# A change to a kernel

A Trainium2 kernel in raw Bass. Each change is traced through the code before it is run; then its result is given, and at the end why.

## The inputs

From the reference program:

~~~python
kernel_name = 'mk_adaln_d2_jaxref_r8_d8c63c'
~~~

The reference program's inputs, by name, type and shape:

~~~text
L0_attn_x: float32 [16, 256, 128]
L0_attn_Wattn: float32 [128, 384]
L0_attn_battn: float32 [384]
L0_attn_Wproj: float32 [128, 128]
L0_attn_bproj: float32 [128]
L0_attn_embk: float32 [128, 8]
L0_attn_embv: float32 [128, 8]
L0_ffn_gate_w: float32 [128, 8]
L0_ffn_c_fc: float32 [8, 128, 512]
L0_ffn_fc_bias: float32 [8, 1, 512]
L0_ffn_c_proj: float32 [8, 512, 128]
L0_ffn_proj_bias: float32 [8, 1, 128]
L0_c: float32 [16, 128]
L0_wmod: float32 [128, 768]
L1_attn_wq: float32 [128, 128]
L1_attn_bq: float32 [128]
L1_attn_wk: float32 [128, 128]
L1_attn_bk: float32 [128]
L1_attn_wv: float32 [128, 128]
L1_attn_bv: float32 [128]
L1_attn_wo: float32 [128, 128]
L1_attn_bo: float32 [128]
L1_attn_wi1: float32 [64, 128]
L1_attn_bi1: float32 [64]
L1_attn_wi2: float32 [1, 64]
L1_attn_bi2: float32 [1]
L1_ffn_Wr: float32 [128, 8]
L1_ffn_br: float32 [8]
L1_ffn_Wi: float32 [8, 128, 512]
L1_ffn_bi: float32 [8, 512]
L1_ffn_Wg: float32 [8, 128, 512]
L1_ffn_bg: float32 [8, 512]
L1_ffn_Wo: float32 [8, 512, 128]
L1_ffn_bo: float32 [8, 128]
L1_ffn_gamma: float32 [8, 128]
L1_ffn_beta: float32 [8, 128]
L1_c: float32 [16, 128]
L1_wmod: float32 [128, 768]
~~~

## The kernel

This version passes the check below. Parts that the changes do not touch are left out, as marked.

~~~python
from contextlib import ExitStack
import concourse.bass as bass
from concourse import mybir
ALU = mybir.AluOpType
ACT = mybir.ActivationFunctionType
AX = mybir.AxisListType
F32 = mybir.dt.float32
I32 = mybir.dt.int32
U32 = mybir.dt.uint32
P = 128
B, T, C, H = 16, 256, 128, 16
HD = C // H
NTOK = B * T
NT = NTOK // P
CH = 512
NCH = NTOK // CH
# ... lines 17 to 24 left out
E = 8
def view(ap, offset, dims):
    return bass.AP(ap.tensor, ap.offset + offset, [list(ap.ap[0])] + dims)
# ... lines 28 to 31 left out
def phase_semaphore(nc, k, name):
# ... lines 33 to 47 left out
def norm_phase(nc, k, name, layer, which, beside, r=None):
    shift_i, scale_i = 3 * which, 3 * which + 1
    with ExitStack() as ctx:
        def sb(n, s, dt=F32):
            return ctx.enter_context(nc.sbuf_tensor(n + name, s, dt))
        def sem(n):
            return phase_semaphore(nc, k, n + name)
        stats = sb("stats", [P, NT, 6])
        moments = sb("moments", [P, NT, 2])
        std, rstd, shift = sb("std", [P, NT]), sb("rstd", [P, NT]), sb("shift", [P, NT])
# ... lines 58 to 67 left out
        block = ctx.enter_context(nc.Block())
# ... lines 69 to 103 left out
        def _(dve):
            for n in range(NCH + 1):
                if n < NCH:
                    dve.wait_ge(turned, n + 1)
                    for j in range(4):
                        m = dve.bn_stats(stats[:, 4 * n + j, :], ps_in[:, n % 3, j * P:(j + 1) * P])
                    m.then_inc(stats_ready, 1)
                    dve.wait_ge(stats_ready, n + 1)
                    dve.nop(nofuse=True)
                    for j in range(4):
                        m = dve.bn_aggr(moments[:, 4 * n + j, :], stats[:, 4 * n + j, :])
                    m.then_inc(var_ready, 1)
                if n >= 1:
                    c = n - 1
                    dve.wait_ge(std_ready, c + 1)
                    dve.reciprocal(rstd[:, 4 * c:4 * c + 4], std[:, 4 * c:4 * c + 4]).then_inc(rstd_ready, 1)
                    dve.wait_ge(rstd_ready, c + 1)
                    if c % 2:
                        dve.scalar_tensor_tensor(out=shift[:, 4 * c:4 * c + 4], in0=moments[:, 4 * c:4 * c + 4, 0], scalar=-1.0,
                                                 in1=rstd[:, 4 * c:4 * c + 4], op0=ALU.mult, op1=ALU.mult).then_inc(shift_ready, 1)
                        continue
                    wait(dve, back, c - 2)
                    for j in range(4):
                        t = 4 * c + j
                        m = dve.tensor_scalar(normed[:, c % 3, j * P:(j + 1) * P], ps_in[:, c % 3, j * P:(j + 1) * P],
                                              moments[:, t, 0:1], rstd[:, t:t + 1], ALU.subtract, ALU.mult)
                    m.then_inc(norm_dve, 1)
        @block.scalar
        def _(act):
# ... lines 133 to 159 left out
            if r:
                act.wait_ge(logit_ready, NCH)
                act.activation(r.logits[:, :, :], ps_logit[:, 0:NT * E].rearrange("p (t e) -> p t e", e=E),
# ... lines 163 to 172 left out
def spread(sp, a, b, paced=None):
    for z in range(2):
        for t in range(TB):
# ... lines 176 to 178 left out
            sp.dma_start(a.q_spread[at:at + HD, b % 2, :, :],
                         bass.AP(a.q_dram.tensor, 64 * z * NTOK + b * T, [[NTOK, HD], [HD * NTOK, 8], [1, T]])
# ... lines 181 to 190 left out
def open_phase(nc, d, k, a):
    with ExitStack() as ctx:
        def sb(n, s, dt=F32):
            return ctx.enter_context(nc.sbuf_tensor(n, s, dt))
        def sem(n):
            return phase_semaphore(nc, k, n)
        x_rows = sb("x_rows", [P, NT, C])
# ... lines 198 to 203 left out
        stats = sb("stats0", [P, NT, 6])
        moments = sb("moments0", [P, NT, 2])
        std, rstd, shift = sb("std0", [P, NT]), sb("rstd0", [P, NT]), sb("shift0", [P, NT])
# ... lines 207 to 214 left out
        x_in = [sem(f"x_in{i}") for i in range(NCH)]
# ... lines 216 to 226 left out
        block = ctx.enter_context(nc.Block())
        @block.sync
        def _(sp):
            def rows(n):
                sp.dma_start(x_rows[:, 4 * n:4 * n + 4, :],
                             d["x"].rearrange("(n p) c -> p n c", p=P)[:, 4 * n:4 * n + 4, :]).then_inc(x_in[n], 16)
# ... lines 233 to 241 left out
            sp.dma_start(bv[:, :], bass.AP(d["L0_attn_battn"].tensor, 2 * C, [[0, P], [1, C]])).then_inc(w_in, 16)
            sp.dma_start(a.far[:, 0:1], bass.AP(d["L0_attn_embk"].tensor, (NREL - 1) * HD, [[0, H], [1, HD], [1, 1]]),
# ... lines 244 to 249 left out
            for line, emb in ((a.ek_line, d["L0_attn_embk"]), (a.ev_line, d["L0_attn_embv"])):
                sp.dma_start(line[0:NREL, :], bass.AP(emb.tensor, 0, [[0, NREL], [1, HD]])).then_inc(line_out, 16)
                sp.dma_start(line[NREL:2 * NREL, :], emb[:, :]).then_inc(line_out, 16)
                sp.dma_start(line[2 * NREL:REL_W, :],
                             bass.AP(emb.tensor, (NREL - 1) * HD, [[0, REL_W - 2 * NREL], [1, HD]])).then_inc(line_out, 16)
            sp.wait_ge(line_out, 16 * 6)
            for line, skew in ((a.ek_line, a.ek_skew), (a.ev_line, a.ev_skew)):
                sp.dma_start(bass.AP(skew.tensor, 0, [[SKEW_W + HD, P], [1, SKEW_W]]),
                             bass.AP(line.tensor, 0, [[0, P], [1, SKEW_W]])).then_inc(skew_out, 16)
# ... lines 259 to 263 left out
            sp.dma_start(ek_wide[:, :], bass.AP(a.ek_skew.tensor, NREL * HD,
                                                [[SKEW_W, P], [1, (T + 2 * TB) * HD]])).then_inc(table_in, 16)
            sp.dma_start(a.ev[:, :], bass.AP(a.ev_skew.tensor, NREL * HD, [[SKEW_W, P], [1, T * HD]])).then_inc(table_in, 16)
# ... lines 267 to 317 left out
        def _(pe):
            def rows_in(n):
                pe.wait_ge(x_in[n], 16)
# ... lines 321 to 343 left out
            rows_in(0)
# ... lines 345 to 348 left out
            rows_in(1)
# ... lines 350 to 357 left out
            for i in range(NCH + 2):
                if 2 <= i < NCH:
                    rows_in(i)
# ... lines 361 to 410 left out
        def _(dve):
            step = Chain(dve, dve_step)
            def chunk_stats(n):
                dve.wait_ge(x_in[n], 16)
# ... lines 415 to 481 left out
def rel_attention_phase(nc, k, a):
    with ExitStack() as ctx:
        def sb(n, s, dt=F32):
            return ctx.enter_context(nc.sbuf_tensor(n, s, dt))
        def sem(n):
            return phase_semaphore(nc, k, n)
# ... lines 488 to 502 left out
        y_done, inv_copied, y_ready, projd, gated, added = (sem(n) for n in ("y_done", "inv_copied", "y_ready", "projd", "gated", "added"))
        summed, inv_ready, inv_spread, inv_turned = (sem(n) for n in ("summed", "inv_ready", "inv_spread", "inv_turned"))
        block = ctx.enter_context(nc.Block())
        PAIRS = NP * B
        STEPS = PAIRS + NP + 1
        def exists(m):
            return 0 <= m < PAIRS
# ... lines 510 to 515 left out
        def store(m, ch):
            return 0 if m % NP < 2 else 1 + ch
# ... lines 518 to 526 left out
        def _(sp):
            for b in range(2, B):
                if b % 2 == 0:
                    sp.wait_ge(a.q_out[b // 2], 16)
                sp.wait_ge(a.rel_ready, b - 1)
                spread(sp, a, b, score)
        @block.gpsimd
        def _(pool):
# ... lines 535 to 540 left out
            def add(b):
                pool.wait_ge(gated, b + 1)
# ... lines 543 to 565 left out
        def _(pe):
# ... lines 567 to 600 left out
            def rel_values(m):
# ... lines 602 to 604 left out
                for w in range(4):
                    for ch in range(len(chunks(m))):
                        for g in range(4):
                            u = 2 * (w % 2) + g // 2
                            t0 = PAIR * j + 16 * w + 4 * g - P * ch
                            x = pe.matmul(ps_r[rows(g), 64 * w:64 * (w + 1)], a.ev[:, HD * t0:HD * (t0 + 4)],
                                          view(probT[:, store(m, ch), 0, (2 * j + w // 2) % 4, :], u * QUADRANT + 4 * (g % 2),
# ... lines 612 to 614 left out
            def values(b, half):
                pe.wait_ge(copied, turns(NP * b + 2 * half + 2))
                pe.wait_ge(v_ready, b + 1)
                if half == 0:
                    wait(pe, gated, b)
# ... lines 620 to 641 left out
            def project(b):
                pe.wait_ge(y_ready, b + 1)
                pe.matmul(ps_y[:, 0, :], a.wproj[:, :], y_T[:, b % 2, :], start=True, stop=True).then_inc(projd, 1)
            for m in range(STEPS):
                b, j = place(m)
                tail = 1 <= b <= B
                if exists(m):
                    scores(m)
                if j == 0:
                    if b >= 2:
                        fold(b - 2, (3,))
                    if exists(m - 1):
# ... lines 654 to 657 left out
                elif j == 1:
                    if tail:
                        values(b - 1, 0)
                    if exists(m - 1):
                        turn(m - 1, 0)
                        turn(m - 1, 1)
                elif j == 2:
                    if exists(m - 1):
# ... lines 666 to 669 left out
                else:
                    if exists(m - 1):
# ... lines 672 to 674 left out
                    if exists(m - 1):
# ... lines 676 to 678 left out
                if exists(m - 1):
                    rel_values(m - 1)
        @block.vector
        def _(dve):
# ... lines 683 to 706 left out
            def normalize(b):
# ... lines 708 to 711 left out
                dve.tensor_tensor(y_T[:, b % 2, :], ps_y[:, 0, :], inv_y[:, :], ALU.mult).then_inc(y_ready, 1)
            dve.memset(probT[:, 0, :, :, :], 0.0)
            dve.memset(probT[:, 2, :, :, :], 0.0).then_inc(low_clear, 1)
            for m in range(STEPS):
                b, j = place(m)
                if exists(m - 2):
                    mask(m - 2)
                if exists(m):
# ... lines 720 to 722 left out
                if exists(m - 1):
# ... lines 724 to 727 left out
        def _(act):
            def exp(m):
                act.wait_ge(subbed, m + 1)
                p_ = split(prob[:, m % 2, 0, :], m)
                act.activation(p_, p_, ACT.Exp).then_inc(expd, 1)
            def copy(m, s):
                j = m % NP
                t = turns(m) + s * len(chunks(m))
                for ch, ks in chunks(m):
                    act.wait_ge(turned, t + 1)
                    act.activation(probT[0:ks, store(m, ch), :, (2 * j + s) % 4, :],
                                   ps_t[0:ks, t % 2, :].rearrange("p (g c) -> p g c", g=GROUPS), ACT.Copy).then_inc(copied, 1)
                    t += 1
            def gate(b):
                act.wait_ge(projd, b + 1)
                wait(act, added, b - 1)
                act.activation(upd[:, b % 2, :], ps_y[:, 0, :], ACT.Identity, scale=k.mod[:, 0, 2, b:b + 1],
                               bias=a.gate_bias[:, b:b + 1]).then_inc(gated, 1)
            act.wait_ge(low_clear, 1)
            for m in range(STEPS):
                b, j = place(m)
                if exists(m - 1):
                    copy(m - 1, 0)
                    copy(m - 1, 1)
                if exists(m):
                    exp(m)
                if j == 0 and b >= 2:
                    gate(b - 2)
KEPT = max(1, int(T * 0.3))
def sparse_loads(sp, d, a):
# ... lines 758 to 766 left out
    sp.dma_start(a.bi2[:, :], bass.AP(d["L1_attn_bi2"].tensor, 0, [[0, P], [1, 1]]),
                 allow_slow_non_contiguous=True).then_inc(a.w_in, 16)
    for i, name in enumerate(("bk", "bv")):
        sp.dma_start(a.bkv[:, i * C:(i + 1) * C],
                     bass.AP(d["L1_attn_" + name].tensor, 0, [[0, P], [1, C]])).then_inc(a.w_in, 16)
    sp.wait_ge(a.w_in, 16 * 12)
TINY = 2.0 ** -126
def middle_phase(nc, k, r, a):
    with ExitStack() as ctx:
        def sb(n, s, dt=F32):
            return ctx.enter_context(nc.sbuf_tensor(n, s, dt))
        def sem(n):
            return phase_semaphore(nc, k, n)
# ... lines 780 to 782 left out
        before = sb("before", [P, 2, T])
        got, rows_in = r.got, r.rows_in
        part = sb("part", [P, 3, 4, C])
        both = sb("both", [P, 2, 4, C])
        stats = sb("stats1", [P, NT, 6])
        moments = sb("moments1", [P, NT, 2])
        std, rstd, shift = sb("std1", [P, NT]), sb("rstd1", [P, NT]), sb("shift1", [P, NT])
# ... lines 790 to 793 left out
        imp_col = sb("imp_col", [P, NT])
# ... lines 795 to 803 left out
        turned, stats_ready, var_ready, std_ready = sem("turned_m"), sem("stats_ready_m"), sem("var_ready_m"), sem("std_ready_m")
        rstd_ready, shift_ready, norm_done = sem("rstd_ready_m"), sem("shift_ready_m"), sem("norm_done_m")
        back, h_ready, const_ready = sem("back_m"), sem("h_ready_m"), sem("const_ready_m")
        w_turned, w_copied, wi2_ready, pool_step = sem("w_turned1"), sem("w_copied1"), sem("wi2_ready"), sem("pool_step_m")
        q_ready, kv_ready, hid_ready, imp_ready = sem("q_ready1"), sem("kv_ready1"), sem("hid_ready1"), sem("imp_ready1")
        q_copied, kv_copied, hid_copied, imp_copied = sem("q_copied1"), sem("kv_copied1"), sem("hid_copied1"), sem("imp_copied1")
        col_turned, col_ready, ranked, bq_ready = sem("col_turned"), sem("col_ready"), sem("ranked"), sem("bq_ready")
        block = ctx.enter_context(nc.Block())
# ... lines 812 to 824 stand in the diff
            step(pool.memset(a.head_mask[:, :], 1.0))
            for p in range(4):
                m = a.head_mask[4 * HD * p:4 * HD * (p + 1), :]
                step(pool.affine_select(out=m, in_=m, compare_op=ALU.is_ge, fill=0.0, base=0,
                                        pattern=[[-HD, 4]], channel_multiplier=1))
                step(pool.affine_select(out=m, in_=m, compare_op=ALU.is_ge, fill=0.0, base=HD - 1,
# ... lines 831 to 836 stand in the diff
                pe.wait_ge(both_ready, 4 * (n + 1))
                wait(pe, added, n)
                for j in range(4):
                    m = pe.transpose(ps_c[:, j * P:(j + 1) * P], both[:, n % 2, j, :], k.ident[:, :])
                m.then_inc(combined, 1)
            def to_rows(n):
                pe.wait_ge(added, n + 1)
                wait(pe, norm_done, n - 1)
# ... lines 845 to 892 left out
                    columns(i - 4)
                if chunk(i - 3):
                    keys_values(i - 3, 0)
                    importance(i - 3)
                if chunk(i):
                    combine(i)
                if chunk(i - 3):
                    keys_values(i - 3, 1)
# ... lines 901 to 907 stand in the diff
                    act.activation(part[:, n % 3, j, :], got[:, 0, t, :], ACT.Copy, scale=r.weight[:, t:t + 1]).then_inc(part_ready, 1)
            def deviation(n):
                act.wait_ge(var_ready, n + 1)
                act.activation(std[:, 4 * n:4 * n + 4], moments[:, 4 * n:4 * n + 4, 1], ACT.Sqrt,
                               bias=k.eps[:, 0:1]).then_inc(std_ready, 1)
            def normalize(n):
                act.wait_ge(shift_ready, n + 1)
                wait(act, back, n - 1)
# ... lines 916 to 960 left out
        def _(dve):
# ... lines 962 to 979 left out
            def weigh(n):
                wait(dve, combined, n - 1)
                for j in range(4):
                    t = 4 * n + j
                    dve.wait_ge(part_ready, t + 1)
                    dve.scalar_tensor_tensor(out=both[:, n % 2, j, :], in0=got[:, 1, t, :], scalar=r.weight[:, NT + t:NT + t + 1],
# ... lines 986 to 998 left out
            def rank(n):
                dve.wait_ge(col_turned, n + 1)
                if n == 0:
                    dve.wait_ge(const_ready, 1)
# ... lines 1003 to 1032 left out
def sparse_attention_phase(nc, k, a):
    with ExitStack() as ctx:
        def sb(n, s, dt=F32):
            return ctx.enter_context(nc.sbuf_tensor(n, s, dt))
        def sem(n):
            return phase_semaphore(nc, k, n)
# ... lines 1039 to 1051 left out
        selected, gathered, k_ready, v_ready = sem("selected"), sem("gathered"), sem("k_ready4"), sem("v_ready4")
        score, maxed, subbed, expd, summed = (sem(n) for n in ("score1", "maxed1", "subbed1", "expd1", "summed1"))
        turned, copied, inv_ready, inv_spread = (sem(n) for n in ("turned1", "copied1", "inv_ready1", "inv_spread1"))
        y_done, inv_copied, y_ready, projd = (sem(n) for n in ("y_done1", "inv_copied1", "y_ready1", "projd1"))
        gated, added, cleared = sem("gated1"), sem("added1"), sem("cleared1")
        block = ctx.enter_context(nc.Block())
        k_at, v_at = 0, P
        ROUNDS = 2 * B
        def exists(m):
            return 0 <= m < ROUNDS
# ... lines 1062 to 1064 left out
        def _(pe):
            def gather(b):
# ... lines 1067 to 1075 left out
                m.then_inc(gathered, 1)
# ... lines 1077 to 1092 left out
            def values(b, heads):
                pe.wait_ge(copied, 8 * (b + 1))
                pe.wait_ge(v_ready, b + 1)
                wait(pe, gated, b)
# ... lines 1097 to 1105 left out
            def project(b):
                pe.wait_ge(y_ready, b + 1)
                pe.matmul(ps_y[:, 0, :], a.wo_T[:, :], y_T[:, b % 2, :], start=True, stop=True).then_inc(projd, 1)
            gather(0)
            for m in range(ROUNDS + 3):
                b, u = m // 2, m % 2
                if exists(m):
# ... lines 1113 to 1115 left out
                if exists(m - 1):
# ... lines 1117 to 1119 left out
                if exists(m - 1):
# ... lines 1121 to 1127 left out
        def _(dve):
            def spread(b):
                dve.wait_ge(gathered, b + 1)
# ... lines 1131 to 1147 left out
            def normalize(b):
                dve.wait_ge(inv_copied, b + 1)
                dve.tensor_tensor(y_T[:, b % 2, :], ps_y[:, 0, :], inv_y[:, :], ALU.mult).then_inc(y_ready, 1)
            spread(0)
            for m in range(ROUNDS + 3):
                b, u = m // 2, m % 2
                if exists(m):
# ... lines 1155 to 1157 left out
                if exists(m - 1):
# ... lines 1159 to 1164 left out
        def _(act):
# ... lines 1166 to 1183 left out
            def gate(b):
                act.wait_ge(projd, b + 1)
                wait(act, added, b - 1)
                act.activation(upd[:, b % 2, :], ps_y[:, 0, :], ACT.Identity, scale=k.mod[:, 1, 2, b:b + 1],
                               bias=a.gate_bias[:, b:b + 1]).then_inc(gated, 1)
            act.wait_ge(cleared, 1)
            split_values(0)
            for m in range(ROUNDS + 3):
# ... lines 1192 to 1194 left out
                if exists(m - 1):
                    copy(m - 1, (0, 1))
                    copy(m - 1, (2, 3))
                if exists(m):
# ... lines 1199 to 1204 left out
        def _(pool):
            def choose(b):
                wait(pool, gathered, b - 1)
                for ch in range(2):
                    m = pool.tensor_scalar(select[:, b % 2, ch, :], a.places[:, :], a.rank[:, 2 * b + ch:2 * b + ch + 1], None,
                                           ALU.is_equal)
                m.then_inc(selected, 1)
            def widen(b):
                pool.wait_ge(inv_ready, b + 1)
                wait(pool, y_done, b - 1)
                pool.tensor_copy(inv_wide[:, b % 2, :, :, :].rearrange("p u h e -> p (u h) e"),
                                 view(row_inv[:, b % 2, 0, :], 0, [[1, 2 * H], [0, HD]])).then_inc(inv_spread, 1)
            def add(b):
                pool.wait_ge(gated, b + 1)
                xs = k.xT[:, b * T:(b + 1) * T]
                pool.tensor_tensor(xs, xs, upd[:, b % 2, :], ALU.add).then_inc(added, 1)
            choose(0)
            pool.memset(v_diag[:, :, :, :], 0.0).then_inc(cleared, 1)
            choose(1)
            for b in range(B + 2):
                if b >= 1 and b + 1 < B:
                    choose(b + 1)
                if 1 <= b <= B:
                    widen(b - 1)
                if b >= 2:
                    add(b - 2)
TOPK = 2
FF = 4 * C
FK = FF // P
CAPACITY = int(1.25 * NTOK * TOPK / E)
XS = 2 * P
MAXH = NTOK // P
SC = NTOK * TOPK // P + E - 1
PAIR_TILES = (SC - E) // 2
XTILES = PAIR_TILES + SC - 2 * PAIR_TILES
def halves(j):
    return 2 if j < PAIR_TILES else 1
def first_half(j):
    return 2 * min(j, PAIR_TILES) + max(j - PAIR_TILES, 0)
KT = TOPK * NT
def route_tables(nc, k, r, name, gate_w, gate_b, weights):
    r.w_in, r.const_ready, pool_step = (phase_semaphore(nc, k, n + name) for n in ("w_in", "const_ready", "pool_step"))
# ... lines 1247 to 1249 left out
    def beside(block):
        @block.sync
        def _(sp):
            sp.dma_start(r.w[:, :], gate_w).then_inc(r.w_in, 16)
            if gate_b is not None:
                sp.dma_start(r.bias[:, :], bass.AP(gate_b.tensor, 0, [[0, P], [1, E]])).then_inc(r.w_in, 16)
            for f, (_, b) in enumerate(weights.fc):
                sp.dma_start(r.fc_biases[:, :, f, :], b.rearrange("e (p f) -> p e f", p=P)).then_inc(r.tables_in, 16)
            for i, t in enumerate(weights.rows):
                sp.dma_start(r.out_rows[:, i, :, :], bass.AP(t.tensor, 0, [[0, P], [1, E * C]])).then_inc(r.tables_in, 16)
            for n in range(NCH):
                sp.wait_ge(r.rows_copied, n + 1)
                sp.dma_start(k.h_dram.rearrange("(n p) c -> p n c", p=P)[:, 4 * n:4 * n + 4, :],
                             r.rows[:, 4 * n:4 * n + 4, :]).then_inc(r.h_stored, 16)
        @block.gpsimd
        def _(pool):
            step = Chain(pool, pool_step)
            def count(out, pattern, base=0, channel_multiplier=0):
                step(pool.iota(out, pattern, base=base, channel_multiplier=channel_multiplier,
                               allow_small_or_imprecise_dtypes=True))
            step(pool.memset(r.earlier[:, :], 1.0))
            step(pool.affine_select(out=r.earlier[:, :], in_=r.earlier[:, :], compare_op=ALU.is_gt, fill=0.0, base=0,
                                    pattern=[[1, P]], channel_multiplier=-1))
            count(r.prio[:, :], [[-1, E]], base=E)
            count(r.steps[:, :, :], [[0, E], [P, MAXH]])
            count(r.lane[:, :], [[1, P]])
            count(r.column[:, :], [[1, SC]])
            count(r.choice_id[:, :], [[P, KT]], base=1, channel_multiplier=1)
            count(r.slot_id[:, :], [[P, SC]], base=TOPK * NTOK + 1, channel_multiplier=1)
            count(r.tile_no[:, 0:PAIR_TILES, :], [[2, PAIR_TILES], [0, E]])
            count(r.tile_no[:, PAIR_TILES:XTILES, :], [[1, XTILES - PAIR_TILES], [0, E]], base=2 * PAIR_TILES)
            pool.sem_inc(r.const_ready, 1)
    return beside
def route_phase(nc, k, r, name, biased, capacity):
    with ExitStack() as ctx:
        def sb(n, s, dt=F32):
            return ctx.enter_context(nc.sbuf_tensor(n + name, s, dt))
        def sem(n):
            return phase_semaphore(nc, k, n + name)
        logit = r.logits
        hit = sb("hit", [P, TOPK, NT, E])
        eq = sb("eq", [P, NT, E])
        top = sb("top", [P, TOPK, NT])
        best = sb("best", [P, NT])
        gap = sb("gap", [P, NT])
        total = sb("total", [P, KT, E])
        upto = sb("upto", [P, KT, E])
        rank = sb("rank_e", [P, KT, E])
        ranked = sb("ranked_e", [P, KT, E])
        keep = sb("keep", [P, KT])
        need = sb("need", [P, E])
        pairs_i, odd_i = sb("pairs_i", [P, E], I32), sb("odd_i", [P, E], I32)
        pairs, odd = sb("pairs", [P, E]), sb("odd", [P, E])
        past, past_odd = sb("past", [P, E]), sb("past_odd", [P, E])
        bound, top_half = sb("bound", [P, E]), sb("top_half", [P, 1])
        start, last = sb("start", [P, E]), sb("last", [P, E])
        late = sb("late", [P, KT, E])
        past_all = sb("past_all", [P, XTILES])
# ... lines 1308 to 1314 stand in the diff
        owner = sb("owner", [P, SC])
        token_f, second, free = sb("token_f", [P, SC]), sb("second", [P, SC]), sb("free", [P, SC])
        ps = ctx.enter_context(nc.psum_tensor("ps_route" + name, [P, 3, CH], F32))
        bias, prio, earlier, steps, tile_no = r.bias, r.prio, r.earlier, r.steps, r.tile_no
        lane, column, choice_id, slot_id = r.lane, r.column, r.choice_id, r.slot_id
        dve_step = sem("dve_step")
        gap_ready, exp_ready, hit_ready, prefix_ready = sem("gap_ready"), sem("exp_ready"), sem("hit_ready"), sem("prefix_ready")
        slot_ready = sem("slot_ready")
        lane_ready, column_ready, placed = sem("lane_ready"), sem("column_ready"), sem("placed")
        block = ctx.enter_context(nc.Block())
        @block.sync
        def _(sp):
            sp.wait_ge(r.h_stored, 16 * NCH)
        @block.gpsimd
        def _(pool):
            pool.wait_ge(slot_ready, 1)
            for n in range(0, KT, 2):
                wait(pool, placed, n - 7)
                pool.tensor_scalar(column_hit[:, n % 8, :], column[:, :], part_f[:, 0, n:n + 1], choice_id[:, n:n + 1],
                                   ALU.is_equal, ALU.mult).then_inc(column_ready, 1)
        @block.tensor
        def _(pe):
            pe.wait_ge(r.const_ready, 1)
            pe.wait_ge(hit_ready, 1)
            h = hit[:, :, :, :].rearrange("p c t e -> p (c t e)")
            pe.matmul(ps[:, 0, :], earlier[:, :], h, start=True, stop=True)
            pe.matmul(ps[:, 1, :], k.ones[:, :], h, start=True, stop=True).then_inc(prefix_ready, 1)
            for n in range(KT):
                pe.wait_ge(lane_ready, n + 1)
                if n % 2 == 0:
                    pe.wait_ge(column_ready, n // 2 + 1)
                pe.matmul(ps[:, 2, 0:SC], lane_hit[:, n % 8, :], column_hit[:, n % 8, :], start=n == 0,
                          stop=n == KT - 1).then_inc(placed, 1)
        @block.scalar
        def _(act):
            act.wait_ge(gap_ready, 1)
            act.activation(gap[:, :], gap[:, :], ACT.Exp).then_inc(exp_ready, 1)
        @block.vector
        def _(dve):
            step = Chain(dve, dve_step)
            def over_e(v, n=NT):
                return view(v, 0, [[1, n], [0, E]])
            def for_all(v, n=NT):
                return view(v, 0, [[0, n], [1, E]])
            dve.wait_ge(r.logits_ready, 1)
            dve.wait_ge(r.const_ready, 1)
# ... lines 1361 to 1363 left out
            for c in range(TOPK):
# ... lines 1365 to 1377 left out
            for e in range(E):
                m = dve.tensor_tensor_scan(view(upto[:, :, :], e, [[E, KT]]), k.ones[:, 0:KT],
                                           view(total[:, :, :], e, [[E, KT]]), 0.0, ALU.mult, ALU.add)
# ... lines 1381 to 1383 left out
            step(dve.tensor_tensor(more[:, :, :], view(upto[:, KT - 1, :], 0, [[1, E], [0, MAXH]]), steps[:, :, :], ALU.is_gt))
# ... lines 1385 to 1403 left out
            step(dve.tensor_tensor(late[:, :, :], rank[:, :, :], for_all(bound[:, :], KT), ALU.is_ge))
            step(dve.tensor_tensor(late[:, :, :], late[:, :, :], for_all(last[:, :], KT), ALU.mult))
            step(dve.tensor_tensor(rank[:, :, :], rank[:, :, :], for_all(start[:, :], KT), ALU.add))
            step(dve.tensor_tensor(rank[:, :, :], rank[:, :, :], late[:, :, :], ALU.add))
            step(dve.tensor_tensor(ranked[:, :, :], rank[:, :, :], hits, ALU.mult))
            step(dve.tensor_reduce(slot[:, :], ranked[:, :, :], AX.X, ALU.add))
            step(dve.tensor_copy(slot_i[:, :], slot[:, :]))
            step(dve.tensor_scalar(part_i[:, 0, :], slot_i[:, :], P.bit_length() - 1, None, ALU.logical_shift_right))
            step(dve.tensor_scalar(part_i[:, 1, :], slot_i[:, :], P - 1, None, ALU.bitwise_and))
            step(dve.tensor_copy(part_f[:, :, :], part_i[:, :, :]))
            dve.sem_inc(slot_ready, 1)
            for n in range(KT):
# ... lines 1416 to 1422 left out
            reached = view(late[:, 0, :], 0, [[E, XTILES], [1, E]])
            step(dve.tensor_scalar(past_all[:, :], view(at, 0, [[E, XTILES]]), top_half[:, 0:1], -float(E), ALU.is_ge, ALU.mult))
            step(dve.tensor_tensor(reached, at, for_all(past[:, :], XTILES), ALU.is_ge))
            step(dve.tensor_tensor(at, at, for_all(past_odd[:, :], XTILES), ALU.is_ge))
# ... lines 1427 to 1432 left out
            step(dve.reciprocal(r.weight[:, 0:NT], best[:, :]))
            step(dve.tensor_tensor(r.weight[:, NT:KT], r.weight[:, 0:NT], gap[:, :], ALU.mult))
# ... lines 1435 to 1437 left out
            dve.wait_ge(placed, KT)
            step(dve.tensor_copy(owner[:, :], ps[:, 2, 0:SC]))
# ... lines 1440 to 1447 left out
UNROLL = 4
LEAD = 2
def choice_rows(sp, k, r, n):
    for c in range(TOPK):
        first = c * NT + 4 * n
        sp.dma_start(r.got[:, c, 4 * n:4 * n + 4, :],
                     k.y_dram.rearrange("(n p) c -> p n c", p=P)[:, first:first + 4, :]).then_inc(r.rows_in[n], 16)
def expert_phase(nc, k, r, name, weights, gated, ahead):
# ... lines 1456 to 1458 left out
    with ExitStack() as ctx:
        def sb(n, s, dt=F32):
            return ctx.enter_context(nc.sbuf_tensor(n + name, s, dt))
        def sem(n):
            return phase_semaphore(nc, k, n + name)
        fc = sb("fc", [P, UNROLL, nf, FF])
        proj = sb("proj", [P, UNROLL, FK, C])
        fc_bias = sb("fc_bias", [P, UNROLL, nf * FK])
        fc_biases, out_rows, tables_in = r.fc_biases, r.out_rows, r.tables_in
        x_rows = sb("x_rows", [P, UNROLL, 2, C])
        x_T = sb("x_T", [P, 2, XS])
        act1 = sb("act1", [P, 2, FK, XS])
        act2 = sb("act2", [P, 2, FK, XS]) if gated else None
        y = sb("y", [P, UNROLL, 2, C])
# ... lines 1473 to 1475 left out
        if gated:
# ... lines 1477 to 1485 left out
        w_in = [sem(f"w_in{i}_") for i in range(UNROLL)]
        x_in = [sem(f"x_in{i}_") for i in range(UNROLL)]
        x_turned, x_copied, fc_ready, act_ready = sem("x_turned"), sem("x_copied"), sem("fc_ready"), sem("act_ready")
        g_ready, out_ready, out_read, y_ready = sem("g_ready"), sem("out_ready"), sem("out_read"), sem("y_ready")
        stored = [sem(f"stored{i}_") for i in range(UNROLL)]
        block = ctx.enter_context(nc.Block())
        def exists(j):
            return 0 <= j < XTILES
# ... lines 1494 to 1520 stand in the diff
                slot, w = n % UNROLL, P * halves(n)
                pe.wait_ge(w_in[slot], 16 * nw * count(n))
                pe.wait_ge(x_copied, n + 1)
                for g in range(2):
                    for l in range(nf):
                        wait(pe, act_ready, 2 * nf * (n - 1) + g * nf + l + 1)
                        for f in (2 * g, 2 * g + 1):
                            m = pe.matmul(ps_h[:, l, g, f % 2, 0:w], fc[:, slot, l, f:FF:FK], x_T[:, slot % 2, 0:w],
                                          start=True, stop=True)
# ... lines 1530 to 1536 stand in the diff
                m.then_inc(x_turned, 1)
            def second_layer(j):
                s = j % UNROLL
                pe.wait_ge(g_ready if gated else act_ready, 2 * j + 2)
                wait(pe, out_read if gated else y_ready, j - 1)
                for h in range(halves(j)):
                    for f in range(FK):
# ... lines 1544 to 1546 left out
            for j in range(-2, XTILES):
                if exists(j + 1):
                    first_layer(j + 1)
                if exists(j + 2):
                    turn(j + 2)
                if exists(j):
                    second_layer(j)
        @block.scalar
        def _(act):
            for n in range(-1, XTILES + 1):
                if exists(n):
                    slot, w = n % UNROLL, P * halves(n)
                    for g in range(2):
                        for l in range(nf):
                            act.wait_ge(fc_ready, 2 * nf * n + g * nf + l + 1)
                            wait(act, out_ready, n - 1)
                            out = (act1, act2)[l]
                            for f in (2 * g, 2 * g + 1):
                                m = act.activation(out[:, slot % 2, f, 0:w], ps_h[:, l, g, f % 2, 0:w],
                                                   ACT.Tanh if l else ACT.Gelu, scale=0.5 if l else 1.0,
                                                   bias=fc_bias[:, slot, l * FK + f:l * FK + f + 1])
                            m.then_inc(act_ready, 1)
                n = n + 1
                if exists(n):
                    act.wait_ge(x_turned, n + 1)
                    wait(act, fc_ready, 2 * nf * (n - 1))
                    act.activation(x_T[:, n % 2, 0:P * halves(n)], ps_x[:, 0:P * halves(n)], ACT.Copy).then_inc(x_copied, 1)
        @block.vector
        def _(dve):
            dve.wait_ge(tables_in, 16 * (nf + nr))
            if gated:
                dve.tensor_scalar(fc_biases[:, :, 1, :], fc_biases[:, :, 1, :], 0.5, None, ALU.mult).then_inc(halved, 1)
            def gate(n, g):
                slot, w = n % 2, P * halves(n)
                dve.wait_ge(act_ready, 4 * n + 2 * g + 2)
                a1 = act1[:, slot, 2 * g:2 * g + 2, 0:w]
                dve.scalar_tensor_tensor(out=a1, in0=act2[:, slot, 2 * g:2 * g + 2, 0:w], scalar=1.0, in1=a1,
                                         op0=ALU.add, op1=ALU.mult).then_inc(g_ready, 1)
            def rows(j):
                e = dve.value_load(r.expert[0:1, bass.ds(j, 1)], min_val=0, max_val=E - 1)
                return [view(out_rows[:, i, bass.ds(e, 1), :], 0, [[1, C]]) for i in range(nr)]
            def each(row, j):
                return view(row, 0, [[0, halves(j)], [1, C]])
            def y_free(j):
                wait(dve, stored[j % UNROLL], 16 * moved(j - UNROLL))
                dve.nop(nofuse=True)
            def finish(j):
                s = j % UNROLL
# ... lines 1595 to 1597 left out
                dve.tensor_tensor(y[:, s, 0:halves(j), :], ps_o[:, s % 2, 0:P * halves(j)].rearrange("p (h c) -> p h c", c=C),
                                  each(out_b, j), ALU.add).then_inc(y_ready, 1)
            def residual(j, out_b):
                s = j % UNROLL
                n = halves(j)
# ... lines 1603 to 1618 left out
            def normalize(j, gamma, beta):
                s = j % UNROLL
                dve.wait_ge(inv_ready, j + 1)
                y_free(j)
                for h in range(halves(j)):
# ... lines 1624 to 1627 left out
                for h in range(halves(j)):
                    m = dve.scalar_tensor_tensor(out=y[:, s, h, :], in0=y[:, s, h, :], scalar=inv_std[:, s % 2, h:h + 1],
                                                 in1=beta, op0=ALU.mult, op1=ALU.add)
                m.then_inc(y_ready, 1)
            for j in range(-1, XTILES):
                if gated:
                    if exists(j):
                        out_b, gamma, beta = rows(j)
                    if exists(j + 1):
                        gate(j + 1, 0)
                    if exists(j):
                        residual(j, out_b)
                    if exists(j + 1):
                        gate(j + 1, 1)
                    if exists(j):
                        normalize(j, gamma, beta)
                elif exists(j):
                    finish(j)
        @block.gpsimd
        def _(pool):
            if gated:
                pool.memset(exponent[:, :], -0.5).then_inc(exponent_ready, 1)
                pool.wait_ge(exponent_ready, 1)
            def gather(j):
                slot = j % UNROLL
                for h in range(halves(j)):
                    c = first_half(j) + h
                    pool.indirect_dma_start(out=x_rows[:, slot, h, :], out_offset=None, in_=k.h_dram,
                                            in_offset=bass.IndirectOffsetOnAxis(ap=r.token[:, c:c + 1], axis=0)).then_inc(x_in[slot], 16)
            def scatter(j):
                slot = j % UNROLL
                pool.wait_ge(y_ready, j + 1)
                pool.nop(nofuse=True)
                for h in range(halves(j)):
                    c = first_half(j) + h
                    pool.indirect_dma_start(out=k.y_dram, out_offset=bass.IndirectOffsetOnAxis(ap=r.dest[:, c:c + 1], axis=0),
                                            in_=y[:, slot, h, :], in_offset=None).then_inc(stored[slot], 16)
# ... lines 1665 to 1671 stand in the diff
                    pool.tensor_tensor(inv_std[:, j % 2, 0:halves(j)], moments[:, j % 2, 0:halves(j), 1], exponent[:, 0:halves(j)], ALU.pow).then_inc(inv_ready, 1)
                if exists(j + UNROLL):
                    pool.wait_ge(x_turned, j + 1)
                    if gated:
                        pool.wait_ge(out_read, j + 1)
                    pool.nop(nofuse=True)
                    gather(j + UNROLL)
def final_phase(nc, d, k, r):
    with ExitStack() as ctx:
        def sb(n, s, dt=F32):
            return ctx.enter_context(nc.sbuf_tensor(n, s, dt))
        def sem(n):
            return phase_semaphore(nc, k, n)
        got, rows_in = r.got, r.rows_in
        part = sb("part_f", [P, 3, 4, C])
        both = sb("both_f", [P, 2, 4, C])
# ... lines 1688 to 1691 left out
        turned, copied, stored = sem("turned_f"), sem("copied_f"), sem("stored_f")
        block = ctx.enter_context(nc.Block())
# ... lines 1694 to 1696 left out
        def _(pe):
            def combine(n):
                pe.wait_ge(both_ready, 4 * (n + 1))
                wait(pe, added, n - 1)
                for j in range(4):
                    m = pe.transpose(ps_c[:, n % 2, j * P:(j + 1) * P], both[:, n % 2, j, :], k.ident[:, :])
                m.then_inc(combined, 1)
            def to_rows(n):
                pe.wait_ge(added, n + 1)
                wait(pe, copied, n - 1)
                for j in range(4):
                    t = 4 * n + j
                    m = pe.transpose(ps_r[:, n % 2, j * P:(j + 1) * P], k.xT[:, t * P:(t + 1) * P], k.ident[:, :])
                m.then_inc(turned, 1)
            for i in range(NCH + 1):
                if chunk(i):
                    combine(i)
                if chunk(i - 1):
                    to_rows(i - 1)
        @block.scalar
        def _(act):
            def weigh(n):
                act.wait_ge(rows_in[n], 16 * TOPK)
                wait(act, both_ready, 4 * (n - 2))
                for j in range(4):
                    t = 4 * n + j
                    act.activation(part[:, n % 3, j, :], got[:, 0, t, :], ACT.Copy, scale=r.weight[:, t:t + 1]).then_inc(part_ready, 1)
            for i in range(NCH + 2):
                if chunk(i):
                    weigh(i)
                if chunk(i - 2):
                    act.wait_ge(turned, i - 1)
                    act.activation(rows[:, i - 2, :], ps_r[:, i % 2, :], ACT.Copy).then_inc(copied, 1)
        @block.vector
        def _(dve):
            def weigh(n):
                wait(dve, combined, n - 1)
                for j in range(4):
                    t = 4 * n + j
                    dve.wait_ge(part_ready, t + 1)
                    dve.scalar_tensor_tensor(out=both[:, n % 2, j, :], in0=got[:, 1, t, :], scalar=r.weight[:, NT + t:NT + t + 1],
                                             in1=part[:, n % 3, j, :], op0=ALU.mult, op1=ALU.add).then_inc(both_ready, 1)
            def add(n):
                dve.wait_ge(combined, n + 1)
                for s in range(2):
                    b = 2 * n + s
                    xs = k.xT[:, b * T:(b + 1) * T]
                    m = dve.scalar_tensor_tensor(out=xs, in0=ps_c[:, n % 2, s * T:(s + 1) * T], scalar=k.mod[:, 1, 5, b:b + 1],
                                                 in1=xs, op0=ALU.mult, op1=ALU.add)
                m.then_inc(added, 1)
            for i in range(NCH + 1):
                if chunk(i):
                    weigh(i)
                if chunk(i - 1):
                    add(i - 1)
        @block.sync
        def _(sp):
            for n in range(LEAD, NCH):
                choice_rows(sp, k, r, n)
            out = d["out"].rearrange("(n p) c -> p n c", p=P)
            for n in range(NCH):
                sp.wait_ge(copied, n + 1)
                sp.dma_start(out[:, 4 * n:4 * n + 4, :], rows[:, n, :].rearrange("p (j c) -> p j c", j=4)).then_inc(stored, 16)
            sp.wait_ge(stored, 16 * NCH)
def experts(nc, d, k, name, layer, gate_w, gate_b, capacity, weights, gated, ahead, then):
    with ExitStack() as ctx:
        def sb(n, s, dt=F32):
# ... lines 1764 to 1769 stand in the diff
            def tb(n, s):
                return early.enter_context(nc.sbuf_tensor(n + name, s, F32))
            k.hT = tb("hT", [P, NTOK])
            r.w, r.bias, r.prio, r.earlier = tb("gate_w", [P, E]), tb("gate_b", [P, E]), tb("prio", [P, E]), tb("earlier", [P, P])
            r.steps, r.tile_no = tb("steps", [P, E, MAXH]), tb("tile_no", [P, XTILES, E])
            r.lane, r.column = tb("lane", [P, P]), tb("column", [P, SC])
            r.choice_id = tb("choice_id", [P, KT])
            r.slot_id = tb("slot_id", [P, SC])
            r.rows, r.logits = tb("h_rows", [P, NT, C]), tb("logit", [P, NT, E])
            norm_phase(nc, k, "_n" + name, layer, 1, route_tables(nc, k, r, name, gate_w, gate_b, weights), r)
            route_phase(nc, k, r, name, gate_b is not None, capacity)
        r.got = sb("got", [P, TOPK, NT, C])
        r.rows_in = [phase_semaphore(nc, k, f"rows_in{n}_" + name) for n in range(NCH)]
        expert_phase(nc, k, r, "_x" + name, weights, gated, ahead)
# ... lines 1784 to 1790 left out
def layers_between(nc, d, k):
    with ExitStack() as ctx:
        def sb(n, s, dt=F32):
            return ctx.enter_context(nc.sbuf_tensor(n, s, dt))
        a = Place()
        a.qT, a.kv = sb("qT1", [P, NTOK]), sb("kv1", [P, NT, 2 * C])
        a.wo_T, a.bo, a.gate_bias = sb("wo_T", [P, C]), sb("bo1", [P, 1]), sb("gate_bias1", [P, B])
        a.rank, a.places = sb("rank", [P, NT]), sb("places", [P, KEPT])
        a.head_mask = sb("head_mask1", [P, 4])
        with ExitStack() as early:
# ... lines 1801 to 1806 left out
            a.w_in = phase_semaphore(nc, k, "w_in1")
# ... lines 1808 to 1824 left out
def build(nc, d):
    with ExitStack() as ctx:
        def sb(n, s, dt=F32):
            return ctx.enter_context(nc.sbuf_tensor(n, s, dt))
# ... lines 1829 to 1834 left out
        k.y_dram = nc.dram_tensor("y_dram", (TOPK * NTOK + SC * P, C), F32, kind="Internal").ap()
# ... lines 1836 to 1838 left out
def layer0_attention(nc, d, k):
    with ExitStack() as ctx:
        def sb(n, s, dt=F32):
            return ctx.enter_context(nc.sbuf_tensor(n, s, dt))
# ... lines 1843 to 1848 left out
        a.qT, a.kT, a.v = sb("qT0", [P, NTOK]), sb("kT0", [P, NTOK]), sb("v0", [P, NT * C])
# ... lines 1850 to 1854 left out
        a.row_no, a.row_part, a.row_t = sb("row_no", [P, 1], I32), sb("row_part", [P, 2], I32), sb("row_t", [P, 1])
# ... lines 1856 to 1890 left out
~~~

## The check

Each version is built for the chip and then run in the instruction-level simulator with its race detector on. The run must end, and the outputs must be finite and agree with the reference within bounds. A version can fail by a data race, a semaphore race, a deadlock, NaN or inf, wrong values, a read of memory that it has not written, or a refusal by the build. The simulator fills memory that was never written with NaN and refuses most reads of bytes that still belong to an earlier tile.

## Change 1, to the kernel above

~~~diff
--- before.py
+++ after.py
@@ -812,13 +812,18 @@
         STEPS = NCH + 5
         def chunk(n):
             return 0 <= n < NCH
-        @block.sync
-        def _(sp):
-            for n in range(LEAD, NCH):
-                choice_rows(sp, k, r, n)
         @block.gpsimd
         def _(pool):
             step = Chain(pool, pool_step)
+            def pull(n):
+                for j in range(4):
+                    for c in range(TOPK):
+                        t = 4 * n + j
+                        pool.indirect_dma_start(out=got[:, c, t, :], out_offset=None, in_=k.y_dram,
+                                                in_offset=bass.IndirectOffsetOnAxis(ap=r.slot[:, c * NT + t:c * NT + t + 1], axis=0)
+                                                ).then_inc(rows_in[n], 16)
+            for n in range(3):
+                pull(n)
             step(pool.memset(before[:, :, :], -TINY))
             step(pool.affine_select(out=before[:, :, :], in_=before[:, :, :], compare_op=ALU.is_gt, fill=0.0, base=0,
                                     pattern=[[P, 2], [-1, T]], channel_multiplier=1))
@@ -831,6 +836,8 @@
                                         pattern=[[HD, 4]], channel_multiplier=-1))
             pool.iota(a.places[:, :], [[1, KEPT]], base=0, channel_multiplier=0,
                       allow_small_or_imprecise_dtypes=True).then_inc(const_ready, 1)
+            for n in range(3, NCH):
+                pull(n)
         @block.tensor
         def _(pe):
             def combine(n):
@@ -901,7 +908,7 @@
         @block.scalar
         def _(act):
             def weigh(n):
-                act.wait_ge(rows_in[n], 16 * TOPK)
+                act.wait_ge(rows_in[n], 16 * 4 * TOPK)
                 wait(act, both_ready, 4 * (n - 2))
                 for j in range(4):
                     t = 4 * n + j
@@ -1308,7 +1315,7 @@
         more = sb("more", [P, E, MAXH])
         slot = sb("slot_f", [P, KT])
         tile_e = sb("tile_e", [P, XTILES])
-        slot_i, part_i = sb("slot_i", [P, KT], I32), sb("part_i", [P, 2, KT], I32)
+        slot_i, part_i = r.slot, sb("part_i", [P, 2, KT], I32)
         part_f = sb("part_f", [P, 2, KT])
         lane_hit = sb("lane_hit", [P, 8, P])
         column_hit = sb("column_hit", [P, 8, SC])
@@ -1494,27 +1501,42 @@
         def count(j):
             return j // UNROLL + 1
         def moved(j):
+            if not gated:
+                return count(j) if j >= 0 else 0
             return sum(halves(i) for i in range(j % UNROLL, j + 1, UNROLL)) if j >= 0 else 0
+        def gathered(j):
+            return sum(halves(i) for i in range(j % UNROLL, j + 1, UNROLL))
         @block.sync
         def _(sp):
             if gated:
                 sp.wait_ge(halved, 1)
             else:
                 sp.wait_ge(tables_in, 16 * (nf + nr))
+            def store(j):
+                c, h = first_half(j), halves(j)
+                sp.wait_ge(y_ready, j + 1)
+                sp.dma_start(k.y_dram[c * P:(c + h) * P, :].rearrange("(h p) c -> p h c", p=P),
+                             y[:, j % UNROLL, 0:h, :]).then_inc(stored[j % UNROLL], 16)
             for j in range(XTILES):
                 s = j % UNROLL
                 wait(sp, out_ready, j - UNROLL + 1)
+                if not gated and exists(j - UNROLL):
+                    store(j - UNROLL)
                 e = sp.value_load(r.expert[0:1, j:j + 1], min_val=0, max_val=E - 1)
                 for f, (w, _) in enumerate(weights.fc):
                     sp.dma_start(fc[:, s, f, :], w[bass.ds(e, 1), :, :].rearrange("o p f -> (o p) f")).then_inc(w_in[s], 16)
                 sp.dma_start(proj[:, s, :, :], weights.proj[bass.ds(e, 1), :, :].rearrange("o (p f) c -> (o p) f c", p=P)).then_inc(w_in[s], 16)
                 sp.dma_start(fc_bias[:, s, :], fc_biases[:, bass.ds(e, 1), :, :]).then_inc(w_in[s], 16)
+            if not gated:
+                for j in range(XTILES - UNROLL, XTILES):
+                    store(j)
             if ahead:
                 ahead(sp)
             for i in range(UNROLL):
                 sp.wait_ge(stored[i], 16 * moved(XTILES - 1 - (XTILES - 1 - i) % UNROLL))
-            for n in range(LEAD):
-                choice_rows(sp, k, r, n)
+            if gated:
+                for n in range(LEAD):
+                    choice_rows(sp, k, r, n)
         @block.tensor
         def _(pe):
             def first_layer(n):
@@ -1530,7 +1552,7 @@
                         m.then_inc(fc_ready, 1)
             def turn(n):
                 slot = n % UNROLL
-                pe.wait_ge(x_in[slot], 16 * moved(n))
+                pe.wait_ge(x_in[slot], 16 * gathered(n))
                 wait(pe, x_copied, n)
                 for h in range(halves(n)):
                     m = pe.transpose(ps_x[:, h * P:(h + 1) * P], x_rows[:, slot, h, :], k.ident[:, :])
@@ -1665,7 +1687,7 @@
             for j in range(UNROLL):
                 gather(j)
             for j in range(XTILES + 1):
-                if exists(j - 1):
+                if gated and exists(j - 1):
                     scatter(j - 1)
                 if gated and exists(j):
                     pool.wait_ge(var_ready, j + 1)
@@ -1764,6 +1786,7 @@
             return ctx.enter_context(nc.sbuf_tensor(n + name, s, dt))
         r = Place()
         r.weight, r.expert = sb("weight", [P, KT]), sb("expert", [P, XTILES], I32)
+        r.slot = sb("slot", [P, KT], I32)
         r.token, r.dest = sb("token", [P, SC], I32), sb("dest", [P, SC], I32)
         r.fc_biases, r.out_rows = sb("fc_biases", [P, E, len(weights.fc), FK]), sb("out_rows", [P, len(weights.rows), E, C])
         with ExitStack() as early:
~~~

### Trace

1. The hunks, in the diff's order.
 - Middle phase: the SP block calling `choice_rows` for n from LEAD goes; `pull(n)` on Pool gathers `y_dram` rows into `got` through `r.slot`, incrementing `rows_in[n]`. Chunks 0 to 2 come before the masks, 3 to 7 after.
 - `weigh`: the wait becomes `16 * 4 * TOPK`.
 - Route: `slot_i` is now `r.slot`.
 - Expert helpers: `moved` is `count(j)` when not gated; `gathered` keeps the old sum.
 - Expert SP: `store(j)` writes `y` to `y_dram` on `stored`; a tail loop is added; early `choice_rows` is gated only.
 - `turn` waits on `gathered(n)`; `scatter` is gated only; `r.slot` [P, KT] I32 is allocated in `experts`.

2. Sizes. NTOK = 4096, NT = 32, NCH = 8, KT = 64. SC = 8192 // 128 + 7 = 71, PAIR_TILES = 31, XTILES = 31 + 71 - 62 = 40. `y_dram` has 8192 + 9088 = 17280 rows.

3. Is every indirect source row written? `store(0)` writes rows 0..255. Tile 30 has c = 60, h = 2, so rows 7680..7935. Tile 31 has c = 62, h = 1. Tile 39 has c = 62 + 8 = 70, so rows 8960..9087. The 71 columns are covered once, without a gap.

4. Is a slot number the row number of that expert output? The route code takes `slot_i >> 7` as column and `slot_i & 127` as lane, matched to iotas printed without a base, so zero-based. The one-hot product places a choice at [lane, column], and the gather for tile j reads `r.token[:, c:c + 1]` with c = `first_half(j) + h`. The result lies in `y[lane, slot, h, :]` and is stored under "(h p) c -> p h c" at row `(first_half(j) + h) * 128 + lane`, which is the slot number. The numbering agrees.

5. Does the column order of `r.slot` match `got`? The choice id is 128 * n + p + 1 over KT columns, and the old load read row block `c * NT + 4 * n`. The new code reads column `c * NT + t`, t = 4n + j, into `got[:, c, t, :]`. For n = 7, j = 3, c = 1 that is column 63. The weights use `t` and `NT + t`, so the pairing is kept.

6. Who writes `r.slot`, and does it survive? `step(dve.tensor_copy(slot_i[:, :], slot[:, :]))` writes all 64 columns in the route phase. It is allocated in `experts` outside `early`, so closing `early` does not free it. The printed later uses only read it. Some lines after it are left out (1416 to 1422, 1427 to 1432, 1435 to 1437, 1440 to 1447); no printed line overwrites it. How capacity treats `slot` is also in left-out lines; the old path needed every choice placed too, because it read all 8192 choice rows, and SC holds them all without a capacity limit.

7. `stored` counts when not gated. `store` adds 16 per tile. Tile 0: `y_free(0)` uses moved(-4) = 0. Tile 4: moved(0) = 1, so 16, met by `store(0)`. Tile 20: moved(16) = 5, so 80, after stores 0, 4, 8, 12, 16. Tile 39: moved(35) = 9, so 144. The ending waits name tiles 36 to 39, each count 10, so 160. The loop stores 0..35 and the tail 36..39, ten per slot. Could two stores of one slot mix their sixteen increments? `finish(j)` must see the full earlier total before `y_ready` rises for the next store of that slot, so they cannot.

8. Can SP deadlock? At j = 4 it waits `out_ready` 1, then in `store(0)` `y_ready` 1. Tile 0 had its weights at j = 0 and `finish(0)` needs no store. At j = 20 it waits `y_ready` 17; tile 16 needs weights issued at j = 16 and `stored[0]` from `store(12)`, issued at j = 16 before those weights. At the tail, `store(36)` waits `y_ready` 37, with weights loaded and `store(32)` issued at j = 36. No wait points at a later SP instruction. Weight reuse keeps its own `out_ready` wait.

9. Does the store read finished `y`? `finish` increments `y_ready` on the `tensor_tensor` that writes `y[:, s, 0:halves(j), :]`, and `store` waits j + 1 before the same extent. The Trainium skill's PSUM page says engine-attached updates fire on completion, so SP sees written bytes.

10. Expert Pool queue without `scatter`. It issues gathers 0..3, then for each j waits `x_turned` j + 1 before gather j + 4. `turn(n)` waits 16 * `gathered(n)`: n = 0 gives 2 DMAs and 32; n = 4 gives 64; n = 39 sums tiles 3, 7, ..., 27 at two each and 31, 35, 39 at one, so 17 DMAs and 272. The gather increments match. Removing `y_ready` from Pool leaves `x_rows` reuse guarded by `x_turned`.

11. `rows_in` in the middle phase. `pull` issues 4 * 2 = 8 DMAs per chunk at 16 each, so 128, and `weigh` waits 16 * 4 * 2 = 128. The Trainium skill's DMA page says partial totals over DMAs sharing a semaphore prove nothing; here the wait is the full total of all eight. `rows_in[0]` and `rows_in[1]` no longer receive early increments in the ungated phase. DVE reads `got[:, 1]` after `part_ready`, which follows ACT's wait.

12. Are `y_dram` and `got` ordered across phases? SP waits all four `stored` totals before the expert block ends, and the pulls lie in the next block. Each pull writes its own `got` column, so pulls need no order among themselves. In the gated pass `moved`, `scatter` and the early row loads retain their previous expressions. The caller tying `middle_phase` to the ungated pass is left out; the new condition and stores fit that pairing.

13. Pool neighbours and legality. The pulls stand ahead of mask steps on unrelated memory, and `const_ready` is incremented before chunk 3, so DVE's `rank` is not held by later pulls. Source in DRAM, I32 [P, 1] offsets, SBUF destination of 128 floats: the same form as `gather`. Do 64 gathers overrun descriptor space? 64 * 128 = 8192 row descriptors per side; 16 partitions of 16 KiB hold 16384 of 16 bytes. Growth of SBUF is 256 bytes in the expert phase; no space sum is made here.

14. The riskiest new access is the indirect read of `y_dram` by `r.slot`. It is closed by the matching row numbering, the stores covering rows 0..9087, and `sp.wait_ge(stored[i], 16 * moved(...))`. The remaining doubt is the left-out route lines and the pairing of phases. No printed line leads to a fault, so the forecast is a pass.

Verdict before the run: it passes the check (chance of passing: 83 in 100).

### Result

The version failed with a data race.

~~~text
RaceCondition: Serialization hazard (Pool instruction with Q7 core 2 reading SBUF partitions 32-47 then Pool instruction with Q7 core 0 reading SBUF partitions 32-47): the earlier instruction completes at semaphore $129 >= 128 and engine Pool has only waited for $129 >= 0 when the current instruction issues; two Q7 cores both reading, or both writing, the same 16 SBUF partitions at the same time can corrupt data and hang the Pool engine (seen on trn2 hardware). Make the Pool engine wait for the earlier instruction's completion before it issues the current one.
Earlier instruction:
I-14573 :  PL DMACopy out=[dt.float32@got_m0_set+4480:[[8192, 128], [1, 128]]] in=[dt.float32@y_dram_set:[[128, 17280], [1, 128]], dt.int32@slot_m0_set+35:[[64, 128], [1, 1]], R[Pool_last_index_14571]] queue=qPoolDynamic mode=Copy oob_is_err=True cce_op=AluOpType.bypass single_packet=False ant_dge_precooked=False  update:S[rows_in0__m0]+=16
Current instruction:
I-14632 :  PL TensorScalarAffineSelect wait:S[pool_step_m]>=5 out=[dt.float32@head_mask1_set+128:[[4, 32], [1, 4]]] in=[R[Pool_zero], dt.float32@head_mask1_set+128:[[4, 32], [1, 4]]] base=0 pattern=[[-8, 4]] channel_multiplier=1 compare_op=AluOpType.is_ge fill_value=nan  update:S[pool_step_m]++1
~~~

## Trying a fix

The earlier instruction is the last gather of `pull(0)`: j = 3, c = 1 reads `r.slot` column 32 + 3 = 35, and the eighth 16 brings `rows_in[0]` to 128. Core 2 reads the offsets on partitions 32-47. The current one is the first `affine_select` for p = 1: `head_mask` starts at partition 32, and cores count from the operand's start, so core 0 reads 32-47. It waits only for `pool_step_m` 5 (two `before` steps, the memset, two for p = 0), never for `rows_in0`. The added `for n in range(3):` pulls, placed ahead of the masks, set this off; chunks 1 and 2 and p = 2 and 3 share it. Mask selects and offset reads need an ordering. Issuing every pull after the masks supplies it without making Pool await gathers.

~~~diff
--- before.py
+++ after.py
@@ -823,6 +823,4 @@
                                                 in_offset=bass.IndirectOffsetOnAxis(ap=r.slot[:, c * NT + t:c * NT + t + 1], axis=0)
                                                 ).then_inc(rows_in[n], 16)
-            for n in range(3):
-                pull(n)
             step(pool.memset(before[:, :, :], -TINY))
             step(pool.affine_select(out=before[:, :, :], in_=before[:, :, :], compare_op=ALU.is_gt, fill=0.0, base=0,
@@ -837,5 +835,5 @@
             pool.iota(a.places[:, :], [[1, KEPT]], base=0, channel_multiplier=0,
                       allow_small_or_imprecise_dtypes=True).then_inc(const_ready, 1)
-            for n in range(3, NCH):
+            for n in range(NCH):
                 pull(n)
         @block.tensor
~~~

No gather is in flight from this block when a shifted mask select issues. In the other direction, `step` likely waits after each select, and the following `iota` starts at partition 0, so its cores match those of the gathers. Counts stay 128 per chunk, and no printed wait on Pool's masks depends on a pull. The remaining risks are 64 gathers queued in one run, and numbering through left-out route lines that the first fault may have hidden. Chance of passing: 84 in 100.

The patched version passed the check.

The run confirms that with all eight pulls behind the mask steps the check passes; the patched version was not run on a chip. It cures the fault, keeps every gather, and gives up only the overlap of chunks 0 to 2 with mask building. That `step` waits after the last select is a guess at left-out lines, marked likely in the forecast. The 64 gathers in one run and the row numbering met no fault here.

## Why change 1 failed

The rule comes from the message: two Q7 cores must not both read, or both write, the same 16 SBUF partitions at once. Separate buffers do not help, since the cores of a compute instruction are counted from its operand's start partition. Before the change `choice_rows` loaded `got` from the SP queue, so no Pool gather of that phase was outstanding at the masks.

A chip can be harmed: the message reports corruption and Pool hangs seen on trn2.

The trace in hindsight. Step 13 went wrong: "The pulls stand ahead of mask steps on unrelated memory". It took different buffers to make neighbouring Pool instructions independent, and checked only `const_ready` timing, operand form, descriptor space and SBUF growth. It never compared which core serves which partitions. The printed slice `4 * HD * p` gives starts of 0, 32, 64 and 96, against offset columns that start at 0, and `then_inc(rows_in[n], 16)` has no matching Pool wait.

Step 11's count of 128 is right, but in the middle phase the printed wait for it is ACT's. The counts in steps 2, 3, 7 and 10 hold on recount. Step 14's "No printed line leads to a fault" falls with step 13.

To carry over. When a change puts indirect DMAs on the Pool queue next to Pool compute, compare operand start partitions as well as buffers: a compute operand that does not start at partition 0 can put a different Q7 core on partitions that the DMA's cores also read or also write. Whichever of the two is issued first, look for a Pool wait on its full completion, or a Pool drain, before the other.
